# A change to a kernel

A Trainium2 kernel in raw Bass. Each change is traced through the code before it is run; then its result is given, and at the end why.

## The inputs

The reference program's inputs, by name, type and shape:

~~~text
L0_attn_x: float32 [8, 1024, 256]
L0_attn_Wg: float32 [4, 256, 256]
L0_attn_bg: float32 [4, 256]
L0_attn_Wv: float32 [4, 256, 256]
L0_attn_bv: float32 [4, 256]
L0_attn_Wd: float32 [4, 256, 256]
L0_attn_bd: float32 [4, 256]
L0_attn_gate_W: float32 [256, 4]
L0_ffn_ln_g: float32 [256]
L0_ffn_ln_b: float32 [256]
L0_ffn_bn_g: float32 [256]
L0_ffn_bn_b: float32 [256]
L0_ffn_bn_mean: float32 [256]
L0_ffn_bn_var: float32 [256]
L0_ffn_Wr: float32 [256, 8]
L0_ffn_br: float32 [8]
L0_ffn_W_down: float32 [8, 256, 64]
L0_ffn_b_down: float32 [8, 64]
L0_ffn_W_up: float32 [8, 64, 256]
L0_ffn_b_up: float32 [8, 256]
~~~

## The kernel

This version passes the check below. Parts that the changes do not touch are left out, as marked.

~~~python
from collections import namedtuple
from contextlib import ExitStack
import concourse.bass as bass
from concourse import mybir
ALU = mybir.AluOpType
ACT = mybir.ActivationFunctionType
AX = mybir.AxisListType
F32 = mybir.dt.float32
F16 = mybir.dt.float16
I32 = mybir.dt.int32
P = 128
EPS = 1e-5
X_SCALE = 2.0 ** 11
W_SCALE = 2.0 ** 8
# ... lines 15 to 18 left out
BANKS = 3
CHUNK = 512
Batch = namedtuple("Batch", "n par cut")
Piece = namedtuple("Piece", "q plane c")
def mixer_kernel(nc, x, Wg, bg, Wv, bv, Wd, bd, gate_W, ln_g, ln_b, bn_g, bn_b, bn_mean, bn_var,
                 Wr, br, W_down, b_down, W_up, b_up, out):
    B, S, D = x.shape
    M = Wg.shape[0]
    E, _, H = W_down.shape
    KT = D // P
    T = S // P
# ... lines 30 to 36 stand in the diff
    LN_G, LN_B, BN_G, BN_B, BN_MEAN, BN_VAR = (3 * PLANES + KT * j for j in range(6))
    B_DOWN = BN_VAR + KT
    VECS = B_DOWN + E
    UP1 = KT * 2 * H
    UP2 = UP1 + D
    HB = UP2 + D
    EXPERT = HB + 2
    x_t = x.rearrange("b (t p) d -> b p t d", p=P)
    out_t = out.rearrange("b (t p) d -> b p t d", p=P)
    comb_dram = nc.dram_tensor("comb_dram", [2, M * S], F32, kind="Internal").ap()
    with ExitStack() as ctx:
        def sb(name, shape, dt=F32):
            return ctx.enter_context(nc.sbuf_tensor(name, shape, dt))
        def sem(name):
            return ctx.enter_context(nc.semaphore(name))
        w_hi = sb("w_hi", [P, M * 3, KT, D], F16)
        w_lo = sb("w_lo", [P, M * 3, KT, D], F16)
        w_stage = sb("w_stage", [P, 2, 3, KT, D])
        gw_stage = sb("gw_stage", [P, KT, M])
        gw = sb("gw", [P, KT, 2, M], F16)
# ... lines 57 to 62 left out
        ident = sb("ident", [P, P])
        ones = sb("ones", [P, P])
        neg_half = sb("neg_half", [P, T])
        rank_init = sb("rank_init", [P, T, M])
        order8 = sb("order8", [P, E])
        route_mul = sb("route_mul", [P, KT])
        route_add = sb("route_add", [P, KT])
        small = sb("small", [P, 8, KT])
        x_in = sb("x_in", [P, 2, T, D])
        resid = sb("resid", [P, T, D])
        normed = sb("normed", [P, T, D])
        xh = sb("xh", [P, 2, KT, S], F16)
        xl = sb("xl", [P, 2, KT, S], F16)
        u_split = sb("u_split", [P, 2, KT, S], F16)
        uh, ul = u_split[:, 0], u_split[:, 1]
# ... lines 78 to 85 stand in the diff
        up_in1 = sb("up_in1", [P, S], F16)
        up_in2 = sb("up_in2", [P, S], F16)
# ... lines 88 to 94 stand in the diff
        root = {k: sb("root_" + k, [P, T]) for k in "xaty"}
        mul_by = {k: sb("mul_by_" + k, [P, T]) for k in "xty"}
        mean = {k: sb("mean_" + k, [P, T]) for k in "xt"}
        shift_t = sb("shift_t", [P, T])
        add_y = sb("add_y", [P, T])
        shift_a = sb("shift_a", [P, T])
        logit = sb("logit", [P, T, M])
        beats = sb("beats", [P, 6, T])
        rank = sb("rank", [P, T, M])
        chosen = sb("chosen", [P, T, M])
        chosen_logit = sb("chosen_logit", [P, T, M])
        pair_sum = sb("pair_sum", [P, T])
        margin = sb("margin", [P, T, M])
        share = sb("share", [P, T, M])
        comb = sb("comb", [P, M, T])
        comb_rows = sb("comb_rows", [M * T, P])
# ... lines 111 to 116 left out
        ps_main = ctx.enter_context(nc.psum_tensor("ps_main", [P, BANKS, CHUNK], F32))
        ps_aux = ctx.enter_context(nc.psum_tensor("ps_aux", [P, 4, CHUNK], F32))
        ps_misc = ctx.enter_context(nc.psum_tensor("ps_misc", [P, CHUNK], F32))
        ps_gates = ps_misc[:, 0:2 * T * M].rearrange("p (t a m) -> p t a m", t=T, a=2)
        ps_route = ps_misc[:, 2 * T * M:2 * T * M + E]
        ps_comb = ps_misc[0:M * T, P:2 * P]
        ps_vecs = ps_misc[:, 0:VECS]
        ps_bias = ps_misc[:, P:P + E]
        ps_tok = ps_aux[:].rearrange("p b (a d) -> p (b a) d", a=2)
        vecs_loaded, gw_loaded, misc_loaded = sem("vecs_loaded"), sem("gw_loaded"), sem("misc_loaded")
        w_loaded = [[sem(f"w_loaded{m}_{kind}") for kind in KINDS] for m in range(M)]
# ... lines 128 to 130 left out
        vecs_turned, vecs_ready = sem("vecs_turned"), sem("vecs_ready")
        w_hi_ready, w_lo_ready = sem("w_hi_ready"), sem("w_lo_ready")
        gw_hi_ready, gw_lo_ready = sem("gw_hi_ready"), sem("gw_lo_ready")
        bn_root_in, bn_root, prep_link = sem("bn_root_in"), sem("bn_root"), sem("prep_link")
        bias_turned, experts_ready = sem("bias_turned"), sem("experts_ready")
        main_filled = sem("main_filled")
        main_read = sem("main_read")
        decay_ready = sem("decay_ready")
        input_ready = sem("input_ready")
# ... lines 140 to 146 stand in the diff
        x_normed = sem("x_normed")
        x_turned = sem("x_turned")
        xh_ready, xl_ready = sem("xh_ready"), sem("xl_ready")
        gates_done, mix_link, margin_ready = sem("gates_done"), sem("mix_link"), sem("margin_ready")
        share_ready, comb_ready, comb_turned = sem("share_ready"), sem("comb_ready"), sem("comb_turned")
        comb_copied, comb_saved = sem("comb_copied"), sem("comb_saved")
        comb_loaded = [sem(f"comb_loaded{m}") for m in range(M)]
        a_turned, a_link, a_root_in, a_root = sem("a_turned"), sem("a_link"), sem("a_root_in"), sem("a_root")
        t_free, t_ready, t_link = sem("t_free"), sem("t_ready"), sem("t_link")
# ... lines 156 to 167 left out
        y_used, y_normed = sem("y_used"), sem("y_normed")
# ... lines 169 to 178 left out
        def chunk(c):
            return slice(c * CHUNK, (c + 1) * CHUNK)
        def tile(t):
            return slice(t * P, (t + 1) * P)
        def chunks(c):
            return range(C) if c is None else (c,)
        def tokens(c):
            return slice(0, S) if c is None else chunk(c)
        def tiles(c):
            return range(T) if c is None else range(c * T // C, (c + 1) * T // C)
        def span(c):
            return slice(tiles(c)[0], tiles(c)[-1] + 1)
        def units(c):
            return C if c is None else 1
        def done(b, c=None):
            return C * b.n + (C if c is None else c + 1)
        def pieces(b):
            if b.cut:
                return [Piece(PLANES * c + p, p, c) for c in range(C) for p in range(PLANES)]
            return [Piece(p, p, None) for p in range(PLANES)]
        def banks(b):
# ... lines 200 to 212 stand in the diff
        @block.sync
        def _(sp):
            def load_x_chunk(b, c):
                sp.dma_start(x_in[:, b.par, span(c)],
                             x_t[bass.ds(b.n, 1), :, span(c)].rearrange("a p t d -> p (a t) d")
                             ).then_inc(x_loaded[c], 16)
            def load_x(b):
                for c in range(C):
                    load_x_chunk(b, c)
            def load_matrix(m, kind):
                w = {GATE: Wg, DECAY: Wd, VALUE: Wv}[kind]
                sp.dma_start(w_stage[:, m % 2, kind], w[m].rearrange("(k p) e -> p k e", p=P)
# ... lines 225 to 228 left out
            def load_comb(nx, m):
                sp.dma_start(comb_all[:, m, :],
                             comb_dram[nx.par, m * S:(m + 1) * S].rearrange("(a s) -> a s", a=1)
                             .broadcast_to([P, S])).then_inc(comb_loaded[m], 16)
            def save_comb(nx):
                sp.wait_ge(comb_copied, nx.n + 1)
                sp.dma_start(comb_dram[nx.par].rearrange("(r p) -> r p", p=P), comb_rows[:]
                             ).then_inc(comb_saved, 16)
                sp.wait_ge(comb_saved, 16 * nx.n + 16)
            def load_expert(pv):
                sp.wait_ge(index_ready, 2 * pv.n + 2)
                sp.sem_inc(index_seen, 1)
                e = sp.value_load(index[0:1, 0:1], min_val=0, max_val=E - 1)
                sp.dma_start(expert[:].bitcast(I32),
                             experts[:].bitcast(I32)[:, bass.ds(e, 1), :].rearrange("p a c -> p (a c)")
                             ).then_inc(expert_loaded, 16)
            def store(pv):
                sp.wait_ge(out_ready, done(pv))
                sp.dma_start(out_t[bass.ds(pv.n, 1)].rearrange("a p t d -> p (a t) d"), resid[:]
# ... lines 248 to 253 stand in the diff
            load_matrix(0, DECAY)
            load_matrix(0, VALUE)
            row = 0
            for v in (bg, bv, bd):
                sp.dma_start(vec_rows[row:row + PLANES, :], v.rearrange("m (k p) -> (m k) p", p=P)
                             ).then_inc(vecs_loaded, 16)
                row += PLANES
            for v in (ln_g, ln_b, bn_g, bn_b, bn_mean, bn_var):
                sp.dma_start(vec_rows[row:row + KT, :], v.rearrange("(k p) -> k p", p=P)
                             ).then_inc(vecs_loaded, 16)
                row += KT
            for a in range(2):
                sp.dma_start(vec_rows[row:row + E, a * H:(a + 1) * H], b_down).then_inc(vecs_loaded, 16)
            sp.dma_start(gw_stage[:], gate_W.rearrange("(k p) m -> p k m", p=P)).then_inc(gw_loaded, 16)
            load_mixer(1)
            sp.dma_start(wr[:], Wr.rearrange("(k p) e -> p k e", p=P)).then_inc(misc_loaded, 16)
            sp.dma_start(br_all[:], br.rearrange("(a e) -> a e", a=1).broadcast_to([P, E])).then_inc(misc_loaded, 16)
            for k in range(KT):
                for a in range(2):
                    sp.dma_start(down_stage[:, :, k, a * H:(a + 1) * H],
                                 W_down[:, k * P:(k + 1) * P, :].rearrange("e p h -> p e h")
                                 ).then_inc(experts_loaded, 16)
            for a in range(2):
                sp.dma_start(up_stage[a * H:(a + 1) * H], W_up.rearrange("e h d -> h e d")
                             ).then_inc(experts_loaded, 16)
            for row in (64, 96):
                sp.dma_start(up_bias_stage[row:row + 1], b_up.rearrange("(a e) d -> a e d", a=1)
                             ).then_inc(experts_loaded, 16)
            for m in (2, 3):
                sp.wait_ge(w_hi_ready, 3 * (m - 1))
                sp.wait_ge(w_lo_ready, 3 * (m - 1))
                load_mixer(m)
            save_comb(first)
            for m in range(M):
                load_comb(first, m)
            def run(bt, nx, pv):
                if pv:
                    sp.wait_ge(t_ready, done(pv))
                load_x(nx)
                if pv:
                    sp.wait_ge(experts_ready, 6)
                    load_expert(pv)
                save_comb(nx)
                for m in range(M - 1):
                    sp.wait_ge(weighed, PLANES * bt.n + KT * (m + 1))
                    load_comb(nx, m)
                if pv:
                    store(pv)
                    sp.wait_ge(out_stored, 16 * pv.n + 16)
                    sp.sem_inc(t_free, 1)
                sp.wait_ge(weighed, PLANES * bt.n + PLANES)
                load_comb(nx, M - 1)
            def last(bt, pv):
# ... lines 307 to 309 left out
                for part in range(2 * C):
                    sp.wait_ge(out_ready, C * bt.n + part + 1)
                    s = slice(part * T // (2 * C), (part + 1) * T // (2 * C))
                    sp.dma_start(out_t[bt.n, :, s], t_rows(bt)[:, s]).then_inc(out_stored, 16)
                sp.wait_ge(out_stored, 16 * (B - 1 + 2 * C))
            iterations(sp, run, last)
        @block.gpsimd
        def _(pool):
            pool.memset(ident[:], 0.0).then_inc(ident_zero, 1)
            pool.wait_ge(ident_zero, 1)
            pool.affine_select(out=ident[:], in_=ident[:], compare_op=ALU.not_equal, fill=1.0, base=0,
# ... lines 321 to 323 left out
            for m in range(M):
                pool.memset(rank_init[:, :, m], float(M - 1 - m)).then_inc(pool_consts, 1)
            for e in range(E):
                pool.memset(order8[:, e:e + 1], float(E - e)).then_inc(pool_consts, 1)
            def power(key, ready, rooted, b, c=None):
                pool.wait_ge(ready, done(b, c))
                pool.tensor_tensor(root[key][:, span(c)], root_in[key][:, span(c)], neg_half[:, span(c)],
                                   ALU.pow).then_inc(rooted, units(c))
            pool.wait_ge(pool_consts, 2 + M + E)
            for c in range(C):
                power("x", x_root_in, x_root, Batch(0, 0, False), c)
            def bn_power():
                pool.wait_ge(bn_root_in, 1)
                pool.tensor_tensor(small[:, 1], small[:, 0], neg_half[:, 0:KT], ALU.pow).then_inc(bn_root, 1)
            def multiply(bt, pc):
# ... lines 339 to 354 stand in the diff
                            power("a", a_root_in, a_root, pv)
                        else:
                            bn_power()
                    if p == 2 and pv:
                        power("t", t_root_in, t_root, pv)
                    if p == 3:
                        power("x", x_root_in, x_root, nx)
# ... lines 362 to 372 stand in the diff
                    multiply(bt, pc)
                    if pc.q == 3:
# ... lines 375 to 385 stand in the diff
                for c in range(C):
                    power("y", y_root_in, y_root, bt, c)
            iterations(pool, run, last)
        @block.scalar
        def _(act):
            first = Batch(0, 0, False)
            def mixer_high(m):
                for kind in KINDS:
                    act.wait_ge(w_loaded[m][kind], 16)
                    act.activation(w_hi[:, 3 * m + kind], w_stage[:, m % 2, kind], ACT.Copy, scale=W_SCALE
                                   ).then_inc(w_hi_ready, 1)
            def high_x(nx, c=None):
                for cc in chunks(c):
                    for k in range(KT):
                        act.wait_ge(x_turned, KT * C * nx.n + KT * cc + k + 1)
                        act.activation(xh[:, nx.par, k, chunk(cc)], ps_aux[:, KT * cc + k], ACT.Copy
# ... lines 402 to 405 left out
            def evacuate(bt, i, bank, first):
                pc, c, kind = bank
                m, half = divmod(pc.plane, KT)
                col = BIAS[kind] + KT * m + half
                fresh = i - banks_before(pc) < 3
                behind = 3 if bt.cut and pc.q >= 2 else 1
                if fresh and not (first and pc.q < 2) and not (bt.cut and pc.q in (2, 3)):
                    if kind == GATE:
                        act.wait_ge(input_ready, PLANES * bt.n + pc.q - behind)
                    if kind == DECAY:
                        act.wait_ge(scanned, PLANES * bt.n + pc.q - behind)
# ... lines 417 to 425 left out
            def high_u(pv, c=None):
                for cc in chunks(c):
                    for k in range(KT):
                        act.wait_ge(u_turned, KT * C * pv.n + KT * cc + k + 1)
                        act.activation(uh[:, k, chunk(cc)], ps_aux[:, KT * cc + k], ACT.Copy,
# ... lines 431 to 435 left out
            def hidden_part(pv, c):
                act.wait_ge(down_done, done(pv, c))
                act.activation(h32[H:P, chunk(c)], ps_aux[H:P, 2 + c], ACT.Identity,
                               bias=expert[H:P, HB:HB + 2].bitcast(F32), scale=Q_W * H_SCALE).then_inc(hp_ready, 1)
            def high_h(pv, c):
                act.wait_ge(h_ready, done(pv, c))
                act.activation(up_in1[0:H, chunk(c)], h32[0:H, chunk(c)], ACT.Relu).then_inc(hh_ready, 1)
            act.wait_ge(pool_consts, 2 + M + E)
            act.activation(share[:, 0, 0:1], ones[:, 0:1], ACT.Sigmoid)
            mixer_high(0)
            high_x(first, 0)
            act.wait_ge(gw_loaded, 16)
            act.activation(gw[:, :, 0], gw_stage[:], ACT.Copy, scale=W_SCALE).then_inc(gw_hi_ready, 1)
            high_x(first, 1)
            act.wait_ge(vecs_ready, 1)
            def run(bt, nx, pv):
                for i, bank in enumerate(banks(bt)):
# ... lines 453 to 461 left out
                    elif i == 8:
                        shares(bt)
                    elif i in (3, 9, 15):
# ... lines 465 to 469 left out
                    evacuate(bt, i, bank, pv is None)
            def scale_rows(ts):
                for t in ts:
                    act.activation(y_rows[:, t], ps_tok[:, t], ACT.Identity, bias=add_y[:, t:t + 1],
                                   scale=mul_by["y"][:, t:t + 1]).then_inc(y_normed, 1)
            def last(bt, pv):
# ... lines 476 to 490 left out
                for t in tiles(0):
                    ins = act.activation(normed[:, t], t_rows(bt)[:, t], ACT.Identity, bias=shift_t[:, t:t + 1],
                                         scale=mul_by["t"][:, t:t + 1])
                ins.then_inc(u_first_ready, 1)
# ... lines 495 to 505 left out
        def _(dve):
            def linker(sem_, base, unit=1):
                count = [0]
                def link(ins):
                    count[0] += unit
                    ins.then_inc(sem_, unit)
                    dve.wait_ge(sem_, base + count[0])
                return link
            def chunk_linker(sem_, links, b, c):
                return linker(sem_, C * links * b.n + links * (c or 0), units(c))
            def moments_of(key, rows, link, c=None):
                for t in tiles(c):
                    ins = dve.bn_stats(out=stats[key][:, t], in_=rows(t))
                link(ins)
                even, odd = stats[key][:, span(c), 0:3], stats[key][:, span(c), 3:6]
                mom = moments[key][:, :, span(c)]
                dve.tensor_tensor(mom[:, 0], even[:, :, 1], odd[:, :, 1], ALU.add)
                dve.tensor_tensor(mom[:, 1], even[:, :, 2], odd[:, :, 2], ALU.add)
                link(dve.tensor_tensor(mom[:, 2], even[:, :, 1], odd[:, :, 1], ALU.subtract))
                link(dve.tensor_tensor(mom[:, 3], mom[:, 2], mom[:, 2], ALU.mult))
                link(dve.scalar_tensor_tensor(mom[:, 4], mom[:, 3], D / 4, mom[:, 1], ALU.mult, ALU.add))
# ... lines 527 to 533 left out
            def x_moments(nx, c=None):
                for cc in chunks(c):
                    dve.wait_ge(x_loaded[cc], 16 * nx.n + 16)
                moments_of("x", lambda t: x_in[:, nx.par, t], chunk_linker(x_link, STAT_LINKS, nx, c), c)
                dve.tensor_scalar(root_in["x"][:, span(c)], moments["x"][:, 4, span(c)], 1 / D, EPS,
                                  ALU.mult, ALU.add).then_inc(x_root_in, units(c))
            def normalise(key, rows, root_ready, scaled, ready, b, c=None):
# ... lines 541 to 543 left out
                dve.tensor_scalar(mean[key][:, s], moments[key][:, 0, s], 0.5, None, ALU.mult
                                  ).then_inc(scaled, units(c))
                dve.wait_ge(scaled, done(b, c))
                for t in tiles(c):
                    ins = dve.tensor_scalar(normed[:, t], rows[:, t], mean[key][:, t:t + 1],
                                            mul_by[key][:, t:t + 1], ALU.subtract, ALU.mult)
                ins.then_inc(ready, units(c))
            def normalise_x(nx, c=None):
                normalise("x", x_in[:, nx.par], x_root, x_scaled, x_normed, nx, c)
            def normalise_t(pv, c=None):
                normalise("t", t_rows(pv), t_root, t_scaled, u_ready, pv, c)
            def scale_t(b, c):
# ... lines 556 to 559 left out
                dve.scalar_tensor_tensor(shift_t[:, s], moments["t"][:, 0, s], -0.5, mul_by["t"][:, s],
                                         ALU.mult, ALU.mult).then_inc(t_scaled, units(c))
            def low_x(nx, c=None):
                for cc in chunks(c):
                    for k in range(KT):
                        dve.wait_ge(xh_ready, KT * C * nx.n + KT * cc + k + 1)
                        dve.tensor_tensor(xl[:, nx.par, k, chunk(cc)], ps_aux[:, KT * cc + k],
                                          xh[:, nx.par, k, chunk(cc)], ALU.subtract).then_inc(xl_ready, 1)
            def rank_mixers(nx):
# ... lines 569 to 571 left out
                link(dve.scalar_tensor_tensor(logit[:], ps_gates[:, :, 1], Q_W, logit[:], ALU.mult, ALU.add))
                b = beats[:].rearrange("p c t -> p t c")
                pairs, at = [], 0
                for d in range(1, M):
                    n = M - d
                    ins = dve.tensor_tensor(b[:, :, at:at + n], logit[:, :, 0:n], logit[:, :, d:M], ALU.is_ge)
                    pairs.append((d, n, at))
                    at += n
                link(ins)
                src = rank_init
                for d, n, at in pairs:
                    if d == 1:
                        dve.tensor_copy(rank[:, :, M - 1:M], rank_init[:, :, M - 1:M])
                    link(dve.tensor_tensor(rank[:, :, 0:n], src[:, :, 0:n], b[:, :, at:at + n], ALU.subtract))
                    link(dve.tensor_tensor(rank[:, :, d:M], rank[:, :, d:M], b[:, :, at:at + n], ALU.add))
                    src = rank
                link(dve.tensor_scalar(chosen[:], rank[:], 1.5, None, ALU.is_lt))
                link(dve.tensor_tensor(chosen_logit[:], chosen[:], logit[:], ALU.mult))
                link(dve.tensor_reduce(pair_sum[:], chosen_logit[:], AX.X, ALU.add))
                dve.scalar_tensor_tensor(margin[:], logit[:], 2.0, pair_sum[:].broadcast_to([P, T, M]),
                                         ALU.mult, ALU.subtract).then_inc(margin_ready, 1)
            def weights_of(nx):
                dve.wait_ge(share_ready, nx.n + 1)
                dve.tensor_tensor(comb[:].rearrange("p m t -> p t m"), share[:], chosen[:], ALU.mult
                                  ).then_inc(comb_ready, 1)
            def copy_weights(nx, first):
                dve.wait_ge(comb_turned, nx.n + 1)
                if not first:
                    dve.wait_ge(comb_saved, 16 * nx.n)
                dve.tensor_copy(comb_rows[:], ps_comb).then_inc(comb_copied, 1)
# ... lines 602 to 614 stand in the diff
                    start = carry[:, pc.plane:pc.plane + 1]
                dve.tensor_tensor_scan(states(pc), staged(decay_s, pc, pc.c), staged(value_s, pc, pc.c), start,
                                       ALU.mult, ALU.add).then_inc(scanned, 1)
            def weigh(bt, pc):
                m, half = divmod(pc.plane, KT)
                dve.wait_ge(scanned, PLANES * bt.n + pc.q + 1)
                if half == 0:
                    dve.wait_ge(comb_loaded[m], 16 * bt.n + 16)
                src = states(pc)
# ... lines 624 to 640 stand in the diff
                dve.tensor_scalar(root_in["a"][:, span(c)], moments["a"][:, 4, span(c)], 1 / D, EPS,
                                  ALU.mult, ALU.add).then_inc(a_root_in, units(c))
            def residual(pv, c=None):
                dve.wait_ge(a_root, done(pv, c))
                if not pv.cut:
                    dve.wait_ge(t_free, pv.n + 1)
                s = span(c)
                dve.scalar_tensor_tensor(shift_a[:, s], moments["a"][:, 0, s], 0.5, root["a"][:, s],
                                         ALU.mult, ALU.mult)
                for t in tiles(c):
                    ins = dve.scalar_tensor_tensor(t_rows(pv)[:, t], ps_tok[:, t], root["a"][:, t:t + 1],
                                                   x_in[:, pv.par, t], ALU.mult, ALU.add)
                ins.then_inc(t_ready, units(c))
            def t_moments(pv, c=None):
                dve.wait_ge(t_ready, done(pv, c))
                moments_of("t", lambda t: t_rows(pv)[:, t], chunk_linker(t_link, STAT_LINKS, pv, c), c)
                dve.tensor_scalar(root_in["t"][:, span(c)], moments["t"][:, 4, span(c)], (1.0 + EPS) / D, EPS * EPS,
                                  ALU.mult, ALU.add).then_inc(t_root_in, units(c))
            def low_u(pv, c=None):
                for cc in chunks(c):
                    for k in range(KT):
                        dve.wait_ge(uh_ready, KT * C * pv.n + KT * cc + k + 1)
                        dve.tensor_tensor(ul[:, k, chunk(cc)], ps_aux[:, KT * cc + k], uh[:, k, chunk(cc)],
                                          ALU.subtract).then_inc(ul_ready, 1)
            def route_in(pv):
                link = linker(route_link, ROUTE_LINKS * pv.n)
                dve.wait_ge(uh_ready, KT * C * (pv.n + 1))
                link(dve.tensor_tensor(z_mean[:, 0], u_sums[:, :, 0], u_sums[:, :, 1], ALU.add))
                link(dve.tensor_tensor(z_mean[:, 1], z_mean[:, 0], route_mul[:], ALU.mult))
                link(dve.tensor_tensor(z_mean[:, 2], z_mean[:, 1], route_add[:], ALU.add))
                link(dve.tensor_scalar(z_wr[:, 0], wr[:, 0], z_mean[:, 2, 0:1], None, ALU.mult))
                dve.scalar_tensor_tensor(z_wr[:, 1], wr[:, 1], z_mean[:, 2, 1:2], z_wr[:, 0], ALU.mult, ALU.add
                                         ).then_inc(z_ready, 1)
            def route_logits(pv):
                link = linker(route_link, ROUTE_LINKS * pv.n + 4)
                dve.wait_ge(route_done, pv.n + 1)
                link(dve.tensor_tensor(r8[:, 3], ps_route, br_all[:], ALU.add))
                link(dve.tensor_reduce(r1[:, 0:1], r8[:, 3], AX.X, ALU.max))
                dve.tensor_scalar(r8[:, 0], r8[:, 3], r1[:, 0:1], None, ALU.subtract).then_inc(delta_ready, 1)
            def route_pick(pv):
# ... lines 681 to 684 left out
                link(dve.tensor_reduce(r1[:, 1:2], r8[:, 5], AX.X, ALU.add))
# ... lines 686 to 691 left out
                dve.tensor_scalar(index[:], r1[:, 4:5], -1.0, float(E), ALU.mult, ALU.add).then_inc(index_ready, 1)
                dve.tensor_scalar(r1[:, 5:6], r1[:, 3:4], 1 / (H_SCALE * W_SCALE), None, ALU.mult)
            def join_h(pv, c):
                dve.wait_ge(hp_ready, done(pv, c))
                dve.scalar_tensor_tensor(h32[0:H, chunk(c)], ps_aux[0:H, 2 + c], Q_W * H_SCALE, h32[H:P, chunk(c)],
                                         ALU.mult, ALU.add).then_inc(h_ready, 1)
            def low_h(pv, c=None):
                for cc in chunks(c):
                    dve.wait_ge(hh_ready, done(pv, cc))
                dve.tensor_copy(up_in2[0:H, tokens(c)], up_in1[0:H, tokens(c)])
                dve.scalar_tensor_tensor(up_in1[H:P, tokens(c)], h32[0:H, tokens(c)], 0.0, up_in1[0:H, tokens(c)],
                                         ALU.max, ALU.subtract).then_inc(up_in_ready, units(c))
            def y_moments(pv, c=None):
                dve.wait_ge(up_done, done(pv, c))
                if c != 1:
                    dve.scalar_tensor_tensor(r1[:, 6:7], r1[:, 5:6], 1 / D, r1[:, 5:6], ALU.mult, ALU.mult)
                moments_of("y", lambda t: ps_tok[:, t], chunk_linker(y_link, STAT_LINKS, pv, c), c)
                dve.tensor_scalar(root_in["y"][:, span(c)], moments["y"][:, 4, span(c)], r1[:, 6:7], EPS,
                                  ALU.mult, ALU.add).then_inc(y_root_in, units(c))
            def scale_y(pv, c=None):
                link = chunk_linker(out_link, OUT_LINKS, pv, c)
                s = span(c)
                dve.wait_ge(y_root, done(pv, c))
                link(dve.tensor_scalar(mul_by["y"][:, s], root["y"][:, s], r1[:, 5:6], None, ALU.mult))
                link(dve.scalar_tensor_tensor(add_y[:, s], moments["y"][:, 0, s], -0.5, mul_by["y"][:, s],
                                              ALU.mult, ALU.mult))
                dve.tensor_tensor(add_y[:, s], add_y[:, s], shift_a[:, s], ALU.subtract).then_inc(y_scaled, 1)
            def add_scaled(pv):
                for t in range(T):
                    ins = dve.scalar_tensor_tensor(resid[:, t], ps_tok[:, t], mul_by["y"][:, t:t + 1],
# ... lines 722 to 728 stand in the diff
                ins.then_inc(out_ready, C)
            def finish_late(b, c):
                rows = t_rows(b)
                for t in tiles(c):
                    dve.wait_ge(y_normed, T * b.cut + t + 1)
                    ins = dve.tensor_tensor(rows[:, t], y_rows[:, t], rows[:, t], ALU.add)
                    if b.cut and t % 2:
                        ins.then_inc(out_ready, 1)
                if not b.cut:
                    ins.then_inc(out_ready, C)
            first = Batch(0, 0, False)
            dve.memset(up_in2[H:P, :], 0.0)
            dve.memset(experts[H:P, :, UP2:HB], 0.0).then_inc(rows_zero, 1)
            x_moments(first, 0)
            low_matrix(0, GATE)
            normalise_x(first, 0)
            x_moments(first, 1)
            low_x(first, 0)
            normalise_x(first, 1)
# ... lines 748 to 751 left out
            low_x(first, 1)
# ... lines 753 to 755 left out
            dve.wait_ge(pool_consts, 2 + M + E)
            def prepare_router(link):
# ... lines 758 to 760 left out
                dve.tensor_scalar(small[:, 0], v["var"], EPS, None, ALU.add).then_inc(bn_root_in, 1)
# ... lines 762 to 765 left out
                link(dve.tensor_tensor(route_add[:], small[:, 4], v["bb"], ALU.add))
                link(dve.scalar_tensor_tensor(route_mul[:], small[:, 2], 1 / (X_SCALE * S), v["g"], ALU.mult, ALU.mult))
            def prepare_down(link, k):
# ... lines 769 to 771 left out
                hi = experts[:, :, (2 * k) * H:(2 * k + 1) * H]
                lo = experts[:, :, (2 * k + 1) * H:(2 * k + 2) * H]
                w = down_stage[:, :, k, 0:H]
                link(dve.tensor_scalar(hi, w, small[:, 5, k:k + 1], None, ALU.mult))
                dve.scalar_tensor_tensor(lo, w, small[:, 5, k:k + 1], hi, ALU.mult, ALU.subtract
                                         ).then_inc(experts_ready, 1)
            def prepare_up(link):
                up1 = experts[:, :, UP1:UP2]
                up2 = experts[:, :, UP2:HB]
# ... lines 781 to 787 stand in the diff
                    ins = dve.tensor_scalar(up2[r], up_bias_stage[r], W_SCALE, None, ALU.mult)
                    if row == 64:
                        ins.then_inc(experts_ready, 1)
# ... lines 791 to 796 stand in the diff
                                  H_SCALE, None, ALU.mult).then_inc(experts_ready, 1)
            def piece(b, pc, first=False):
                scan(b, pc, first)
                weigh(b, pc)
            def run(bt, nx, pv):
                pcs = pieces(bt)
                if pv:
                    a_moments(pv)
                else:
                    prep = linker(prep_link, 0)
# ... lines 807 to 809 left out
                    prepare_router(prep)
# ... lines 811 to 815 left out
                piece(bt, pcs[0], pv is None)
# ... lines 817 to 819 left out
                else:
                    prepare_down(prep, 0)
                    mixer_low(3)
                piece(bt, pcs[1], pv is None)
                if pv:
                    normalise_t(pv)
                piece(bt, pcs[2], pv is None)
                x_moments(nx)
                if pv:
                    route_in(pv)
                    low_u(pv)
                    dve.wait_ge(u_turned, KT * C * (pv.n + 1))
                else:
                    dve.wait_ge(x_turned, KT * C)
                normalise_x(nx)
                if pv:
                    route_logits(pv)
                piece(bt, pcs[3], pv is None)
# ... lines 838 to 844 stand in the diff
                rank_mixers(nx)
                if pv:
# ... lines 847 to 866 stand in the diff
                pcs = pieces(bt)
                a_moments(pv)
                piece(bt, pcs[0])
                residual(pv)
                piece(bt, pcs[1])
                t_moments(pv)
                piece(bt, pcs[2])
                normalise_t(pv)
                for q in (3, 4, 5):
                    piece(bt, pcs[q])
                route_in(pv)
                piece(bt, pcs[6])
# ... lines 879 to 881 left out
                piece(bt, pcs[7])
                for q in (8, 9):
                    piece(bt, pcs[q])
                for c in range(C):
                    join_h(pv, c)
                low_h(pv)
                piece(bt, pcs[10])
                y_moments(pv)
                piece(bt, pcs[11])
                scale_y(pv)
                for q in (12, 13):
                    piece(bt, pcs[q])
                a_moments(bt, 0)
# ... lines 895 to 901 stand in the diff
                residual(bt, 1)
                scale_t(bt, 0)
                t_moments(bt, 1)
                normalise_t(bt, 1)
                low_u(bt, 0)
                route_in(bt)
                low_u(bt, 1)
                route_logits(bt)
# ... lines 910 to 922 left out
        def _(pe):
            def turn_rows(ready, c):
                for cc in chunks(c):
                    for k in range(KT):
                        for t in tiles(cc):
                            ins = pe.transpose(ps_aux[:, KT * cc + k, tile(t % (T // C))],
                                               normed[:, t, k * P:(k + 1) * P], ident[:])
                        ins.then_inc(ready, 1)
# ... lines 931 to 933 left out
            def gates(nx):
                pe.wait_ge(xh_ready, KT * C * (nx.n + 1))
                pe.wait_ge(xl_ready, KT * C * (nx.n + 1))
                for t in range(T):
                    n = 0
                    for k in range(KT):
                        for v in (xh, xl):
                            ins = pe.matmul(ps_gates[:, t].rearrange("p a m -> p (a m)"), v[:, nx.par, k, tile(t)],
# ... lines 942 to 944 left out
                ins.then_inc(gates_done, 1)
            def turn_weights(nx):
                pe.wait_ge(comb_ready, nx.n + 1)
                pe.transpose(ps_comb, comb[:].rearrange("p m t -> p (m t)"), ident[:]).then_inc(comb_turned, 1)
            def product(bt, i, bank, first):
                pc, c, kind = bank
                m, half = divmod(pc.plane, KT)
                if pc.plane == 0 and kind == GATE:
                    pe.wait_ge(xh_ready, KT * C * bt.n + KT * (c + 1))
                    pe.wait_ge(xl_ready, KT * C * bt.n + KT * (c + 1))
                if first and half == 0 and c == 0:
                    pe.wait_ge(w_hi_ready, 3 * m + kind + 1)
                    pe.wait_ge(w_lo_ready, 3 * m + kind + 1)
                if not (first and i < BANKS):
                    pe.wait_ge(main_read, EVAC * bt.n + i - BANKS + 1)
                n = 0
                for k in range(KT):
                    for w, v in ((w_hi, xh), (w_lo, xh), (w_hi, xl)):
                        ins = pe.matmul(ps_main[:, i % BANKS], w[:, 3 * m + kind, k, half * P:(half + 1) * P],
# ... lines 964 to 975 stand in the diff
                else:
                    pe.wait_ge(u_ready, C * pv.n + units(c))
                turn_rows(u_turned, c)
            def route(pv):
                pe.wait_ge(z_ready, pv.n + 1)
                pe.matmul(ps_route, ones[:], z_wr[:, 1], start=True, stop=True).then_inc(route_done, 1)
            def down(pv):
                pe.wait_ge(expert_loaded, 16 * pv.n + 16)
                pe.wait_ge(ul_ready, KT * C * (pv.n + 1))
                for c in range(C):
                    i = 0
                    for k in range(KT):
                        for v in (uh, ul):
                            ins = pe.matmul(ps_aux[:, 2 + c], expert[:, 2 * k * H:(2 * k + 2) * H],
                                            v[:, k, chunk(c)], start=(i == 0), stop=(i == 2 * KT - 1))
                            i += 1
                    ins.then_inc(down_done, 1)
            def up(pv, c=None):
                pe.wait_ge(up_in_ready, done(pv, c))
                for t in tiles(c):
                    pe.matmul(ps_tok[:, t], up_in1[:, tile(t)], expert[:, UP1:UP2], start=True, stop=False)
                    ins = pe.matmul(ps_tok[:, t], up_in2[:, tile(t)], expert[:, UP2:HB], start=False, stop=True)
                ins.then_inc(up_done, units(c))
            first = Batch(0, 0, False)
            pe.wait_ge(ident_ready, 1)
            turn_x(first, 0)
            def hidden_bias():
# ... lines 1003 to 1006 left out
                for e in range(E):
                    for k in range(KT):
                        ins = pe.matmul(ps_bias[:, e:e + 1], down_stage[:, e, k], vecs[:, LN_B + k:LN_B + k + 1],
                                        start=(k == 0), stop=(k == KT - 1))
                ins.then_inc(bias_turned, 1)
            def run(bt, nx, pv):
                for i, bank in enumerate(banks(bt)):
                    if not pv:
                        if i == 1:
                            pe.wait_ge(vecs_loaded, 16 * 11)
                            pe.transpose(ps_vecs, vec_rows[:], ident[0:VECS, 0:VECS]).then_inc(vecs_turned, 1)
                            turn_x(bt, 1)
                        if i == 4:
                            pe.wait_ge(vecs_ready, 1)
                            pe.wait_ge(gw_lo_ready, 1)
                            gates(bt)
                        if i == 10:
                            turn_weights(bt)
# ... lines 1025 to 1032 stand in the diff
                            route(pv)
                    if i == 32:
                        if pv:
                            pe.wait_ge(ul_ready, KT * C * (pv.n + 1))
                        turn_x(nx)
                    if i == 37 and pv:
                        pe.wait_ge(xl_ready, KT * C * (nx.n + 1))
                        down(pv)
                    if i == 38:
                        gates(nx)
                    if i == 43 and pv:
                        up(pv)
                    if i == 44:
                        turn_weights(nx)
# ... lines 1047 to 1054 stand in the diff
                        route(pv)
                    if i == 34:
                        down(pv)
                    if i == 38:
# ... lines 1059 to 1068 stand in the diff
                down(bt)
                for c in range(C):
                    up(bt, c)
            iterations(pe, run, last)
_INS = ["L0_attn_x", "L0_attn_Wg", "L0_attn_bg", "L0_attn_Wv", "L0_attn_bv", "L0_attn_Wd", "L0_attn_bd",
        "L0_attn_gate_W", "L0_ffn_ln_g", "L0_ffn_ln_b", "L0_ffn_bn_g", "L0_ffn_bn_b", "L0_ffn_bn_mean",
        "L0_ffn_bn_var", "L0_ffn_Wr", "L0_ffn_br", "L0_ffn_W_down", "L0_ffn_b_down", "L0_ffn_W_up",
        "L0_ffn_b_up"]
def kernel(**inputs):
# ... lines 1078 to 1091 left out
~~~

## The check

Each version is built for the chip and then run in the instruction-level simulator with its race detector on. The run must end, and the outputs must be finite and agree with the reference within bounds. A version can fail by a data race, a semaphore race, a deadlock, NaN or inf, wrong values, a read of memory that it has not written, or a refusal by the build. The simulator fills memory that was never written with NaN and refuses most reads of bytes that still belong to an earlier tile. The race detector takes semaphore waits and drains, with what follows from them, as order. Queue order serves between TensorE's matmuls and transposes, except in the row-tile case below; on another engine it does not order a compute instruction's write after an earlier compute instruction's read, whatever the distance. It also counts as data races, when nothing orders them, two engines on one PSUM bank and 32-partition quadrant, reads included; two matmuls from different row tiles of one tiling mode into one bank and quadrant; and two Pool instructions in which different Q7 cores both read or both write the same 16 partitions, the cores being counted from each operand's start partition. A wait on an engine's compute instruction covers its earlier compute instructions. Most reads of SBUF or PSUM bytes last written under another tensor's name are refused, padding included.

## Change 1, to the kernel above

~~~diff
--- before.py
+++ after.py
@@ -30,7 +30,6 @@
     C = S // CHUNK
     PLANES = M * KT
     EVAC = PLANES * 3 * C
-    ADDS = PLANES - KT
     assert KT == 2 and T == 8 and C == 2 and M == 4 and 2 * H == P and EVAC % BANKS == 0
     assert B % 2 == 0 and B >= 4
     BIAS = {GATE: 0, VALUE: PLANES, DECAY: 2 * PLANES}
@@ -78,8 +77,7 @@
         gate_s = sb("gate_s", [P, 2, S])
         value_s = sb("value_s", [P, 2, S])
         decay_s = sb("decay_s", [P, 2, S])
-        hid = sb("hid", [P, 4, S])
-        acc = sb("acc", [P, 2, KT, S])
+        hid = sb("hid", [P, PLANES, S])
         comb_all = sb("comb_all", [P, M, S])
         carry = sb("carry", [P, PLANES])
         h32 = sb("h32", [P, S])
@@ -88,7 +86,7 @@
         down_stage = u_split[:].bitcast(F32).rearrange("p a k (e j) -> p (a k e) j", j=P).rearrange(
             "p (e k) j -> p e k j", k=KT)
         up_stage = resid[:]
-        up_bias_stage = acc[:, 1].rearrange("p a (e j) -> p (a e) j", j=D)
+        up_bias_stage = hid[:, 6:8].rearrange("p a (e j) -> p (a e) j", j=D)
         stats = {k: sb("stats_" + k, [P, T, 6]) for k in "xaty"}
         moments = {k: sb("moments_" + k, [P, 5, T]) for k in "xaty"}
         root_in = {k: sb("root_in_" + k, [P, T]) for k in "xaty"}
@@ -140,7 +138,6 @@
         scanned = sem("scanned")
         carried = sem("carried")
         weighed = sem("weighed")
-        summed = sem("summed")
         x_loaded = [sem(f"x_loaded{c}") for c in range(C)]
         x_link = sem("x_link")
         x_root_in, x_root, x_scaled = sem("x_root_in"), sem("x_root"), sem("x_scaled")
@@ -200,13 +197,11 @@
             return [(pc, c, kind) for pc in pieces(b) for c in chunks(pc.c) for kind in KINDS]
         def banks_before(pc):
             return 3 * pc.q * (C if pc.c is None else 1)
-        def adds_before(pc):
-            return ADDS * (pc.c or 0) + max(pc.plane - KT, 0)
         y_rows = x_in[:, 0]
         def staged(buf, pc, c):
             return buf[:, pc.q % 2, tokens(c) if pc.c is None else chunk(pc.q // 2 % 2)]
         def states(pc):
-            return hid[:, pc.q % 4, tokens(None) if pc.c is None else chunk(pc.q // 4 % 2)]
+            return hid[:, pc.plane, tokens(pc.c)]
         def t_rows(b):
             return x_in[:, b.par] if b.cut else resid
         block = ctx.enter_context(nc.Block())
@@ -248,6 +243,7 @@
                              ).then_inc(out_stored, 16)
             first = Batch(0, 0, False)
             sp.sem_inc(t_free, 1)
+            sp.sem_inc(y_used, 1)
             load_x_chunk(first, 0)
             load_matrix(0, GATE)
             load_x_chunk(first, 1)
@@ -339,16 +335,8 @@
                 pool.wait_ge(main_read, EVAC * bt.n + banks_before(pc) + 3 * len(chunks(pc.c)))
                 v = staged(value_s, pc, pc.c)
                 pool.tensor_tensor(v, staged(gate_s, pc, pc.c), v, ALU.mult).then_inc(input_ready, 1)
-            def add(bt, pc):
-                pool.wait_ge(weighed, PLANES * bt.n + pc.q + 1)
-                if pc.plane >= 2 * KT:
-                    pool.wait_ge(summed, ADDS * bt.n + adds_before(pc) - KT + 1)
-                a = acc[:, bt.par, pc.plane % KT, tokens(pc.c)]
-                pool.tensor_tensor(a, a, states(pc), ALU.add).then_inc(summed, 1)
             def run(bt, nx, pv):
                 pcs = pieces(bt)
-                if pv:
-                    add(pv, pieces(pv)[-1])
                 for p in range(PLANES):
                     if p == 1:
                         if pv:
@@ -362,11 +350,8 @@
                     multiply(bt, pcs[p])
                     if p == 6 and pv:
                         power("y", y_root_in, y_root, pv)
-                    if p >= 3:
-                        add(bt, pcs[p - 1])
             def last(bt, pv):
                 pcs = pieces(bt)
-                add(pv, pieces(pv)[-1])
                 for pc in pcs[:-1]:
                     if pc.q == 2:
                         power("a", a_root_in, a_root, pv)
@@ -375,11 +360,8 @@
                         power("t", t_root_in, t_root, pv)
                     if pc.q == 14:
                         power("a", a_root_in, a_root, bt, 0)
-                    if pc.q >= 2 and pcs[pc.q - 1].plane >= KT:
-                        add(bt, pcs[pc.q - 1])
                     if pc.q == 11:
                         power("y", y_root_in, y_root, pv)
-                add(bt, pcs[-2])
                 power("a", a_root_in, a_root, bt, 1)
                 for c in range(C):
                     power("t", t_root_in, t_root, bt, c)
@@ -602,13 +584,8 @@
             def scan(bt, pc, first):
                 dve.wait_ge(decay_ready, PLANES * bt.n + pc.q + 1)
                 dve.wait_ge(input_ready, PLANES * bt.n + pc.q + 1)
-                if pc.q < 4:
-                    if not first:
-                        dve.wait_ge(summed, ADDS * bt.n + pc.q - 3)
-                elif not bt.cut or pc.q >= 8:
-                    user = pieces(bt)[pc.q - (8 if bt.cut else 4)]
-                    if user.plane >= KT:
-                        dve.wait_ge(summed, ADDS * bt.n + adds_before(user) + 1)
+                if not first:
+                    dve.wait_ge(a_turned, C * bt.n)
                 start = 0.0
                 if pc.c:
                     dve.wait_ge(carried, pc.plane + 1)
@@ -624,17 +601,11 @@
                 if pc.c == 0:
                     dve.tensor_copy(carry[:, pc.plane:pc.plane + 1], src[:, CHUNK - 1:CHUNK]).then_inc(carried, 1)
                     dve.wait_ge(carried, pc.plane + 1)
-                dst = acc[:, bt.par, half, tokens(pc.c)] if m == 0 else src
-                dve.tensor_tensor(dst, src, comb_all[:, m, tokens(pc.c)], ALU.mult).then_inc(weighed, 1)
+                dve.tensor_tensor(src, src, comb_all[:, m, tokens(pc.c)], ALU.mult).then_inc(weighed, 1)
             def multiply(bt, pc):
                 dve.wait_ge(main_read, EVAC * bt.n + banks_before(pc) + 3)
                 v = staged(value_s, pc, pc.c)
                 dve.tensor_tensor(v, staged(gate_s, pc, pc.c), v, ALU.mult).then_inc(input_ready, 1)
-            def add(bt, pc):
-                dve.wait_ge(weighed, PLANES * bt.n + pc.q + 1)
-                dve.wait_ge(summed, ADDS * bt.n + adds_before(pc))
-                a = acc[:, bt.par, pc.plane % KT, tokens(pc.c)]
-                dve.tensor_tensor(a, a, states(pc), ALU.add).then_inc(summed, 1)
             def a_moments(pv, c=None):
                 dve.wait_ge(a_turned, done(pv, c))
                 moments_of("a", lambda t: ps_tok[:, t], chunk_linker(a_link, STAT_LINKS, pv, c), c)
@@ -722,7 +693,7 @@
                                                    resid[:, t], ALU.mult, ALU.add)
                 ins.then_inc(y_used, 1)
             def shift_out(pv):
-                dve.wait_ge(y_used, pv.n + 1)
+                dve.wait_ge(y_used, pv.n + 2)
                 dve.wait_ge(y_scaled, pv.n + 1)
                 for t in range(T):
                     ins = dve.tensor_scalar(resid[:, t], resid[:, t], add_y[:, t:t + 1], None, ALU.add)
@@ -781,7 +752,7 @@
                 link(dve.tensor_scalar(up1, up_stage, W_SCALE, None, ALU.mult))
                 dve.scalar_tensor_tensor(up2[0:H], up_stage[0:H], W_SCALE, up1[0:H], ALU.mult, ALU.subtract
                                          ).then_inc(experts_ready, 1)
-            def prepare_biases(link):
+            def prepare_up_biases(link):
                 up2 = experts[:, :, UP2:HB]
                 for row in (64, 96):
                     r = slice(row, row + 1)
@@ -791,6 +762,7 @@
                 link(ins)
                 dve.scalar_tensor_tensor(up2[r], up_bias_stage[r], W_SCALE, up2[r], ALU.mult, ALU.subtract
                                          ).then_inc(experts_ready, 1)
+            def prepare_hidden_biases(link):
                 dve.wait_ge(bias_turned, 1)
                 link(dve.tensor_tensor(r8[:, 0], ps_bias, vecs[:, B_DOWN:B_DOWN + E], ALU.add))
                 dve.tensor_scalar(experts[:, :, HB:HB + 2].bitcast(F32).rearrange("p e a -> p (e a)"), r8[:, 0],
@@ -838,7 +810,7 @@
                 if pv:
                     route_pick(pv)
                 low_x(nx)
-                piece(bt, pcs[4])
+                piece(bt, pcs[4], pv is None)
                 if pv:
                     for c in range(C):
                         join_h(pv, c)
@@ -847,20 +819,21 @@
                     low_h(pv)
                 else:
                     prepare_down(prep, 1)
-                piece(bt, pcs[5])
+                piece(bt, pcs[5], pv is None)
                 weights_of(nx)
                 if pv:
                     y_moments(pv)
                 copy_weights(nx, False)
                 if not pv:
                     prepare_up(prep)
-                piece(bt, pcs[6])
+                    prepare_up_biases(prep)
+                piece(bt, pcs[6], pv is None)
                 if pv:
                     scale_y(pv)
                     add_scaled(pv)
                 else:
-                    prepare_biases(prep)
-                piece(bt, pcs[7])
+                    prepare_hidden_biases(prep)
+                piece(bt, pcs[7], pv is None)
                 if pv:
                     shift_out(pv)
             def last(bt, pv):
@@ -895,7 +868,6 @@
                 piece(bt, pcs[14])
                 multiply(bt, pcs[15])
                 piece(bt, pcs[15])
-                add(bt, pcs[15])
                 residual(bt, 0)
                 a_moments(bt, 1)
                 t_moments(bt, 0)
@@ -964,12 +936,20 @@
                                         v[:, bt.par, k, chunk(c)], start=(n == 0), stop=(n == 3 * KT - 1))
                         n += 1
                 ins.then_inc(main_filled, 1)
-            def turn_a(pv, c=None):
-                pe.wait_ge(summed, ADDS * pv.n + ADDS * (1 + (c or 0)))
+            def turn_plane(pv, p, c=None):
+                m, k = divmod(p, KT)
+                pe.wait_ge(weighed, PLANES * pv.n + PLANES * (c or 0) + p + 1)
                 for t in tiles(c):
-                    for k in range(KT):
-                        ins = pe.transpose(ps_tok[:, t, k * P:(k + 1) * P], acc[:, pv.par, k, tile(t)], ident[:])
-                ins.then_inc(a_turned, units(c))
+                    ins = pe.matmul(ps_tok[:, t, k * P:(k + 1) * P], hid[:, p, tile(t)], ident[:],
+                                    is_transpose=True, start=(p == 0 and t % 2 == 0), stop=(m == M - 1),
+                                    skip_group_check=True)
+                if p == PLANES - 1:
+                    ins.then_inc(a_turned, units(c))
+            def turn_planes(pv, ps, c=None):
+                for p in ps:
+                    if p == 0 and not pv.cut:
+                        pe.wait_ge(y_used, pv.n + 1)
+                    turn_plane(pv, p, c)
             def turn_u(pv, c=None):
                 if c == 0:
                     pe.wait_ge(u_first_ready, 1)
@@ -1025,8 +1005,8 @@
                         if i == 20:
                             hidden_bias()
                     if pv:
-                        if i == 8:
-                            turn_a(pv)
+                        if i in (6, 7, 8, 9):
+                            turn_planes(pv, (2 * i - 12, 2 * i - 11))
                         if i == 24:
                             turn_u(pv)
                         if i == 28:
@@ -1047,8 +1027,8 @@
                     product(bt, i, bank, pv is None)
             def last(bt, pv):
                 for i, bank in enumerate(banks(bt)):
-                    if i == 8:
-                        turn_a(pv)
+                    if i in (6, 7, 8, 9):
+                        turn_planes(pv, (2 * i - 12, 2 * i - 11))
                     if i == 23:
                         turn_u(pv)
                     if i == 27:
@@ -1059,10 +1039,10 @@
                         up(pv)
                     if i == 46:
                         pe.wait_ge(y_normed, T // C)
-                        turn_a(bt, 0)
+                        turn_planes(bt, range(PLANES), 0)
                     product(bt, i, bank, False)
                 pe.wait_ge(y_normed, T)
-                turn_a(bt, 1)
+                turn_planes(bt, range(PLANES), 1)
                 turn_u(bt, 0)
                 turn_u(bt, 1)
                 route(bt)
~~~

### Trace

1. Hunks in order.
- `ADDS` goes.
- `hid` becomes `[P, PLANES, S]` and `acc` goes.
- `up_bias_stage` moves from `acc[:, 1]` to `hid[:, 6:8]`.
- `summed` and `adds_before` go; `states` returns `hid[:, pc.plane, ...]`.
- SP adds `sem_inc(y_used, 1)`.
- Pool and DVE lose every `add`.
- `scan` swaps its `summed` waits for `a_turned`; `weigh` writes in place.
- `shift_out` waits for `pv.n + 2`.
- `prepare_biases` splits in two, and the up part runs before piece 6.
- `piece` gets `pv is None` for pieces 4 to 7.
- `turn_a` becomes `turn_plane`/`turn_planes`, which accumulate transposes in `ps_aux`. They run at i = 6 to 9, and in `last` also at 46 and at the end.

2. Space. `PLANES` is 8 and S is 1024. `hid` was 4·1024·4 = 16 KiB and `acc` 2·2·1024·4 = 16 KiB; the new `hid` is 32 KiB. The total is unchanged.

3. Does the PSUM accumulation come out right? `ps_tok` puts two tiles of 256 columns in each 2 KiB bank.
- Plane 0, t = 0: `start=(p == 0 and t % 2 == 0)` clears the whole bank on all four quadrants and writes columns 0–127.
- Plane 0, t = 1: no start, bits clear on columns 256–383, so it overwrites.
- Plane 1: columns 128–255 and 384–511 have clear bits, so it overwrites.
- Planes 2 to 7 find the bits set and add.

The Trainium skill's PSUM page states this per-column rule and limits "never accumulates" to transposes of 1- or 2-byte elements. Here the operands are F32 and the identity is `ident[:]`. The sum over m is the old sum, and no other `ps_aux` writer sits between i = 6 and i = 9 in the printed lines.

4. Can the transposes overwrite `ps_aux` while it is still read? In `run(bt=n)`, pv.n = n−1, and the first plane waits `y_used >= n`. SP supplies 1 and `add_scaled(0..n-2)` supplies n−1. For n = 1 the SP increment alone meets it. For n = 2 `add_scaled(0)` must have ended, and that covers DVE's earlier `y_moments` read. In batch 0 the last readers of `ps_aux` are `high_x`/`low_x` of batch 1, and `gates(nx)` at i = 38 makes PE wait for `xh_ready` and `xl_ready`. In `last`, the cut batch waits for `y_normed`, T/C and then T. These places are ordered.

5. Can different increments of `y_used` meet one wait? `add_scaled(0)` runs only after `turn_planes` for batch 0, through `a_moments`, and that turn waited for value 1, which only SP can have given. Later increments all come from DVE. `shift_out` for pv.n = 0 waits for 2, which needs both. The count holds.

6. Deadlock at i = 6 to 9? Plane 7 of pv needs `weighed >= 8·pv.n + 8`, reached by DVE at the end of the previous run. `product` 8 needs `main_read` through bank 5, all in piece 0. In the printed waits, piece 0's GATE evacuation needs `input_ready >= 8n − 1` and its DECAY needs `scanned >= 8n − 1`, both from the previous batch. So PE reaches i = 9, `a_turned` rises, and `a_moments(pv)` opens DVE. Some of ACT's lines, 417–425 and 453–469, are left out. No cycle shows in the printed lines.

7. Is `hid` reuse between batches ordered? `scan` writes `hid[:, plane]` after `a_turned >= C*bt.n`. For bt.n = 1 that is 2, given by plane 7's last transpose with `units(None)` = 2. TensorE completes matmuls in program order, so planes 0 to 6 are covered. In the cut batch, the two chunks of a plane are different columns. In `weigh`, `src` is read and written by one instruction after the `scanned` wait, and for c = 0 the carry copy is awaited through `carried`. These close.

8. Does `up_bias_stage` survive in `hid[:, 6:8]`? E·D = 8·256 = 2048 elements, exactly planes 6 and 7, in rows 64 and 96. SP loads them at the start; no scan before piece 6 touches those planes. So the values are intact while pieces 0 to 5 run.

9. Is piece 6 of batch 0 ordered after DVE's last read of that stage? The new order in `run`, with pv None, is `prepare_up(prep)`, `prepare_up_biases(prep)`, `piece(bt, pcs[6], True)`, `prepare_hidden_biases(prep)`. The reads:
- row 64: `dve.tensor_scalar(up2[r], up_bias_stage[r], ...)`;
- row 96: the same, then `link(ins)`, whose wait covers both;
- then `dve.scalar_tensor_tensor(up2[r], up_bias_stage[r], W_SCALE, up2[r], ...).then_inc(experts_ready, 1)` with r = 96:97. No wait follows it in the function.

The next DVE instruction is in `scan`: waits on `decay_ready >= 7` and `input_ready >= 7`, the `a_turned` wait skipped by `first`, `start = 0.0`, then `tensor_tensor_scan(states(pc), ...)`, which writes `hid[:, 6, 0:1024]` on all partitions, row 96 included.

10. Does either wait follow from that read? `input_ready` 7 is Pool's `multiply` of piece 6, after `main_read`. `decay_ready` 7 is ACT's evacuation, with printed wait `scanned >= 5` (piece 4) and `input_ready >= 5`. PE's `product` 36 to 41 needs `main_read` and mixer weights already split. None waits on `experts_ready` in the printed lines; the visible waiter for it is SP, `experts_ready, 6`, in a later run. Could lines 1003–1006 of `hidden_bias` wait for it? That call is at i = 20, ahead of the products for pieces 4 and 5, whereas this `scalar_tensor_tensor` comes after piece 5 on DVE; such a wait would hang. So no edge exists.

11. Does queue order serve? By the check, on an engine other than TensorE it does not order a write after an earlier read. The Trainium skill's VectorE page likewise says the per-op DRAIN is not a visibility fence between same-engine instructions. The earlier version had the stage in `acc[:, 1]`, not written until batch 1, and its next link after `bias_turned` covered this read. The split moves that link, in `prepare_hidden_biases`, behind piece 6. The pair on `hid` plane 6, partition 96, is therefore an unordered read and write. Plane 7 is safe: the `scanned` wait in `weigh` of piece 6 comes before it.

12. Remaining: the engines and memories of the new operands are legal (F32 SBUF into F32 PSUM), and `experts_ready` still totals 6. The forecast is a data race in batch 0, between the row-96 `scalar_tensor_tensor` and the scan of piece 6. It is present on every schedule because no semaphore joins them. No other fault was found ahead of it; the main doubt is the unseen ACT lines.

Verdict before the run: it fails with a data race (chance of passing: 8 in 100).

### Result

The version failed with a data race.

~~~text
RaceCondition: Single-core race (core 0)
WRITE(hid) without proper synchronization with prior op READ(hid) which is DVE instruction #146, but this WRITE is only synchronized with DVE instructions through #145.
Prior Instruction I-1799 : DVE TensorScalarPtr wait:S[prep_link]>=10 out=[dt.float16@experts_set+591872:[[6160, 1], [770, 8], [1, 256]]] in=[dt.float32@hid_set+792576:[[8192, 1], [1, 2048]], 256, dt.float16@experts_set+591872:[[6160, 1], [770, 8], [1, 256]]] op0=AluOpType.mult reverse0=False op1=AluOpType.subtract reverse1=False apply_transpose=False is_tensor_scalar_addr=False is_scalar_tensor_tensor=True is_tensor_tensor_scan=False negate_second_output=False  update:S[experts_ready]++1
Current Instruction I-1802 : DVE TensorScalarPtr wait:S[input_ready]>=7 out=[dt.float32@hid_set+6144:[[8192, 128], [1, 1024]]] in=[dt.float32@decay_s_set:[[2048, 128], [1, 1024]], 0, dt.float32@value_s_set:[[2048, 128], [1, 1024]]] op0=AluOpType.mult reverse0=False op1=AluOpType.add reverse1=False apply_transpose=False is_tensor_scalar_addr=False is_scalar_tensor_tensor=True is_tensor_tensor_scan=True negate_second_output=False  update:S[scanned]++1
~~~

## Why change 1 failed

Another version passed the same check. Against the failing version:

~~~diff
--- before.py
+++ after.py
@@ -586,6 +586,8 @@
                 dve.wait_ge(input_ready, PLANES * bt.n + pc.q + 1)
                 if not first:
                     dve.wait_ge(a_turned, C * bt.n)
+                elif pc.plane == 6:
+                    dve.wait_ge(experts_ready, 5)
                 start = 0.0
                 if pc.c:
                     dve.wait_ge(carried, pc.plane + 1)
~~~

The unlinked last read of the staged biases causes it. In batch 0 `prepare_up_biases` ends with `dve.scalar_tensor_tensor(up2[r], up_bias_stage[r], W_SCALE, up2[r], ...)` for row 96, which increments `experts_ready` but is followed by no wait. `up_bias_stage` is now `hid[:, 6:8]`. The next DVE engine instruction is the scan of piece 6, writing plane 6 on all 128 partitions.

The message's addresses agree: 96·8192 + 6144 = 792576 is the read, and 6144 is the start of the write. The scan's waits (`decay_ready`, `input_ready`) rest on older DVE work, such as the scan of piece 4. The coverage through #145 comes from the link's own wait, `prep_link>=10`, which the message shows on the read; the read itself is #146. With `first` true the `a_turned` wait is skipped.

The deciding rule is the check's: queue order on DVE does not order a write after an earlier read. Before the change the stage was `acc[:, 1]`, first written in batch 1, and the link after `bias_turned` covered the read.

The repair's `elif pc.plane == 6:` with `dve.wait_ge(experts_ready, 5)` cures it: two from `prepare_down`, one from `prepare_up`, one for row 64, and the fifth from the read itself.

On a chip (not run), the VectorE page's held model has the scan wait: its inputs start in quadrant 0, the previous SBUF input in quadrant 3, so it starts only once earlier Vector instructions finish. By that model only the checker objects.

The trace in hindsight. The forecast was right, by the true cause. Step 9 decided it: it found the row-96 read with no following wait, then the plane-6 scan; step 10 showed that neither wait of the scan follows from that read, and step 11 named the rule. Recounted: `decay_ready` 7 does rest on `scanned >= 5`, `experts_ready` does total 6, and a wait for the fifth count in `hidden_bias` at i = 20 would hang, since pieces 4 and 5 need products 24 to 35. Step 6 rested partly on left-out ACT lines; the other version's pass settles that doubt about deadlock for the check.

To carry over. When a staging view is moved onto a buffer that is written sooner, find the last read of the stage and check that a semaphore wait or an explicit drain covering that read, not only the one before it, precedes the first new write, even on the same Vector queue.
